# Placement of the distance-16 pair features (rounded and residual parts) in the `tail` operand of the CIN kernel

A Trainium2 kernel in raw Bass, reviewed for correctness before it was run.

## The reference

~~~python
import numpy as np
import jax
import jax.numpy as jnp
def _softmax(x, axis=-1):
    return jax.nn.softmax(x, axis=axis)
def _gelu(x):
    return jax.nn.gelu(x, approximate=True)
def _silu(x):
    return jax.nn.silu(x)
def _sigmoid(x):
    return jax.nn.sigmoid(x)
def _layernorm(x, axis=-1, eps=1e-05):
    m = jnp.mean(x, axis=axis, keepdims=True)
    v = jnp.var(x, axis=axis, keepdims=True)
    return (x - m) / jnp.sqrt(v + eps)
def _scatter_add(tgt, idx, src, axis=0):
    return tgt.at[idx].add(src)
def _segment_sum(src, seg, n):
    return jax.ops.segment_sum(src, seg, n)
kernel_name = 'mk_rec_standalone_d1_rec_r8_3d0e9f'
def setup_inputs(seed: int=0):
    np.random.seed(seed)
    _w = jnp.asarray
    def _rec_inputs():
        import jax
        import jax.numpy as jnp
        _rk = jax.random.key(seed)
        r_inputs = -0.000520686 + 1.00062 * jax.random.normal(jax.random.fold_in(_rk, 1), (512, 256), jnp.float32)
        return r_inputs
    r_inputs = _rec_inputs()
    def _L0_rec_setup():
        import jax, jax.numpy as jnp
        import numpy as np
        NUM_FIELDS = 32
        EMBED_DIM = 64
        CIN_UNITS = [128, 128, 128]
        BATCH = 1024
        key = jax.random.key(seed)
        ks = jax.random.split(key, 9)
        inputs = jax.random.normal(ks[0], (BATCH, NUM_FIELDS * EMBED_DIM), dtype=jnp.float32)
        W1 = jax.random.normal(ks[1], (CIN_UNITS[0], NUM_FIELDS * NUM_FIELDS), dtype=jnp.float32) * 0.02
        b1 = jax.random.normal(ks[2], (CIN_UNITS[0],), dtype=jnp.float32) * 0.02
        W2 = jax.random.normal(ks[3], (CIN_UNITS[1], NUM_FIELDS * CIN_UNITS[0]), dtype=jnp.float32) * 0.02
        b2 = jax.random.normal(ks[4], (CIN_UNITS[1],), dtype=jnp.float32) * 0.02
        W3 = jax.random.normal(ks[5], (CIN_UNITS[2], NUM_FIELDS * CIN_UNITS[1]), dtype=jnp.float32) * 0.02
        b3 = jax.random.normal(ks[6], (CIN_UNITS[2],), dtype=jnp.float32) * 0.02
        fc_W = jax.random.normal(ks[7], (1, sum(CIN_UNITS)), dtype=jnp.float32) * 0.02
        fc_b = jax.random.normal(ks[8], (1,), dtype=jnp.float32) * 0.02
        return {'inputs': inputs, 'W1': W1, 'b1': b1, 'W2': W2, 'b2': b2, 'W3': W3, 'b3': b3, 'fc_W': fc_W, 'fc_b': fc_b}
    _L0_rec_all = _L0_rec_setup()
    _L0_rec_in = {k: v for k, v in _L0_rec_all.items() if k in ('W1', 'b1', 'W2', 'b2', 'W3', 'b3', 'fc_W', 'fc_b')}
    del _L0_rec_all
    return {'r_inputs': r_inputs, 'L0_rec_W1': _L0_rec_in['W1'], 'L0_rec_b1': _L0_rec_in['b1'], 'L0_rec_W2': _L0_rec_in['W2'], 'L0_rec_b2': _L0_rec_in['b2'], 'L0_rec_W3': _L0_rec_in['W3'], 'L0_rec_b3': _L0_rec_in['b3'], 'L0_rec_fc_W': _L0_rec_in['fc_W'], 'L0_rec_fc_b': _L0_rec_in['fc_b']}
def reference(r_inputs, L0_rec_W1, L0_rec_b1, L0_rec_W2, L0_rec_b2, L0_rec_W3, L0_rec_b3, L0_rec_fc_W, L0_rec_fc_b):
    import jax
    import jax.numpy as jnp
    def _L0_rec_ref(inputs, W1, b1, W2, b2, W3, b3, fc_W, fc_b):
        import jax, jax.numpy as jnp
        import numpy as np
        NUM_FIELDS = 32
        EMBED_DIM = 64
        CIN_UNITS = [128, 128, 128]
        BATCH = 1024
        X0 = inputs.reshape(-1, NUM_FIELDS, EMBED_DIM)
        Xi = X0
        pools = []
        for W, b in ((W1, b1), (W2, b2), (W3, b3)):
            out_ch = W.shape[0]
            m = Xi.shape[1]
            Wr = W.reshape(out_ch, NUM_FIELDS, m)
            Xi = jnp.einsum('bhd,bmd,ohm->bod', X0, Xi, Wr) + b[None, :, None]
            pools.append(Xi.sum(axis=-1))
        concat = jnp.concatenate(pools, axis=-1)
        return concat @ fc_W.T + fc_b
    y = _L0_rec_ref(r_inputs, L0_rec_W1, L0_rec_b1, L0_rec_W2, L0_rec_b2, L0_rec_W3, L0_rec_b3, L0_rec_fc_W, L0_rec_fc_b)
    return y
_drawn_inputs = setup_inputs
def setup_inputs(seed=0):
    import zlib
    import numpy as np
    out = dict(_drawn_inputs(seed))
    spreads = {}
    factors = {}
    for name, (base, spread) in spreads.items():
        noise = np.random.default_rng([zlib.crc32(name.encode()), seed]).standard_normal(out[name].shape)
        drawn = base * np.exp(spread * noise) if base else spread * noise
        out[name] = jnp.asarray(drawn.astype(out[name].dtype))
    for name, factor in factors.items():
        out[name] = (out[name] * factor).astype(out[name].dtype)
    return out
~~~

## The kernel before

This version gave wrong values:

~~~text
output 0 (64, 1): relative error 2.351e-01 (under 2e-2 is asked for); farthest at (47, 0): -3.8009018898010254 for -1.6773189306259155
~~~

~~~python
from contextlib import ExitStack
import concourse.bass as bass
from concourse import mybir
P = 128
B = 64
H = 32
D = 64
M = 128
COLS = B * D
N = 512
CHUNKS = COLS // N
J = P // H
TILES = 4
HALF = H // 2
LAG = 3
FIRST = [0, 0, 3, 2]
STEP = [0, 4, 8, 4]
PAIR = [(0, 1), (1, 2), (3, 2), (0, 3)]
PITCH = H + HALF
TURN = FIRST[3] + STEP[3] * (J - 1)
TURN_B = TURN + STEP[2] + 7
S_LEN = (H + TURN) * PITCH + H + TURN_B
ROWS = TILES * P + 3 * HALF + 3 * H
def cin_kernel(nc, x2, w1, w2, w3, vecs, fc_b, out):
    f32 = mybir.dt.float32
    f32r = mybir.dt.float32r
    ALU = mybir.AluOpType
    ACT = mybir.ActivationFunctionType
    AX = mybir.AxisListType
    ctx = ExitStack()
    with ctx:
        def sb(name, shape, dt=f32):
            return ctx.enter_context(nc.sbuf_tensor(name, shape, dt))
        def pb(name, shape):
            return ctx.enter_context(nc.psum_tensor(name, shape, f32))
        def sem(name):
            return ctx.enter_context(nc.semaphore(name))
        early = ExitStack()
        def early_sb(name, shape, dt=f32):
            return early.enter_context(nc.sbuf_tensor(name, shape, dt))
        early_sb("features_of_chunks_0_to_3", [P, CHUNKS // 2 * 2 * TILES * N])
        w3_sb = early_sb("w3_sb", [P, H * M])
        w1_sb = early_sb("w1_sb", [P, H * H])
        xb16 = early_sb("xb16", [P, N])
        xp = early_sb("xp", [P, D // 4, B])
        xp_hi = early_sb("xp_hi", [P, D // 4 * B], f32r)
        xp_lo = early_sb("xp_lo", [P, D // 4 * B], f32r)
        w2_sb = early_sb("w2_sb", [P, H * M])
        s_sb = early_sb("s_sb", [P, S_LEN])
        a_sb = early_sb("a_sb", [P, H, H + 1])
        gap = CHUNKS * 2 * TILES * N - (CHUNKS // 2 * 2 * TILES * N + 2 * H * M + H * H + N
                                        + 3 * (D // 4 * B) + (S_LEN + 7) // 8 * 8 + H * (H + 1))
        early_sb("gap_and_x1_of_chunks_0_to_3", [P, gap + CHUNKS // 2 * N])
        xa16 = early_sb("xa16", [P, N])
        z16 = early_sb("z16", [P, N])
        z16_hi = early_sb("z16_hi", [P, N], f32r)
        z16_lo = early_sb("z16_lo", [P, N], f32r)
        early.close()
        feat = sb("feat", [P, CHUNKS, 2, TILES, N], f32r)
        x1 = sb("x1", [P, CHUNKS, N])
        tail = sb("tail", [3 * HALF, CHUNKS, N], f32r)
        lin = sb("lin", [3 * H, CHUNKS, N], f32r)
        rep = sb("rep", [P, 2, 4, N])
        w1_hi = sb("w1_hi", [P, TILES, M], f32r)
        w1_lo = sb("w1_lo", [P, TILES, M], f32r)
        w1_tail = sb("w1_tail", [3 * HALF, M], f32r)
        a_hi = sb("a_hi", [P, TILES, M], f32r)
        a_lo = sb("a_lo", [P, TILES, M], f32r)
        a_tail = sb("a_tail", [3 * HALF, M], f32r)
        c_w = sb("c_w", [3 * H, M], f32r)
        ident = sb("ident", [P, P])
        vec = sb("vec", [P, 6])
        b23 = sb("b23", [P, 2])
        v_sb = sb("v_sb", [P, H + 1])
        v_rep = sb("v_rep", [P, H, 4])
        rows_sb = sb("rows_sb", [P, ROWS])
        q_sb = sb("q_sb", [P, 1])
        ones = sb("ones", [P, 1])
        xsum = sb("xsum", [P, B])
        total = sb("total", [P, 2, B])
        y_sb = sb("y_sb", [1, B])
        fcb_sb = sb("fcb_sb", [1, 1])
        z_ps = pb("z_ps", [P, TILES, N])
        x1_ps = pb("x1_ps", [P, N])
        a_ps = [pb("a_ps0", [P, N]), pb("a_ps1", [P, N])]
        misc_ps = pb("misc_ps", [P, N])
        A_ROWS = 11
        a_parts = [(a_ps[0], 0, 11), (a_ps[1], 11, 22), (misc_ps, 22, 32)]
        q_ps = misc_ps[:, 500:501]
        y_ps = misc_ps[0:1, 0:B]
        rep_in = [[sem(f"rep_in{i}_{r}") for r in range(4)] for i in range(2)]
        vec_in, w1_in, x16_in, xp_in = sem("vec_in"), sem("w1_in"), sem("x16_in"), sem("xp_in")
        w3_in = [sem("w3_in0"), sem("w3_in1")]
        w2_in = [sem("w2_in0"), sem("w2_in1")]
        tail_in, lin_lo_in, out_done = sem("tail_in"), sem("lin_lo_in"), sem("out_done")
        z_done, hi_done, lo_done = sem("z_done"), sem("hi_done"), sem("lo_done")
        z16_done, hi16_done, lo16_done = sem("z16_done"), sem("hi16_done"), sem("lo16_done")
        xp_hi_done, xp_lo_done, lin_hi_done = sem("xp_hi_done"), sem("xp_lo_done"), sem("lin_hi_done")
        ident_done, ones_done, b23_done = sem("ident_done"), sem("ones_done"), sem("b23_done")
        s_main, s_ext, rows_done = sem("s_main"), sem("s_ext"), sem("rows_done")
        wt_ready, wt_hi, wt_lo = sem("wt_ready"), sem("wt_hi"), sem("wt_lo")
        v_ready, v_saved, a_ready, a_saved = sem("v_ready"), sem("v_saved"), sem("a_ready"), sem("a_saved")
        q_ready, q_saved = sem("q_ready"), sem("q_saved")
        x1_ready, x1_saved = sem("x1_ready"), sem("x1_saved")
        b_ready, prod_done, xsum_done = sem("b_ready"), sem("prod_done"), sem("xsum_done")
        acc_done, total_done, y_ready, y_done = sem("acc_done"), sem("total_done"), sem("y_ready"), sem("y_done")
        def custom(t, offset, dims):
            full = t[:] if len(t.shape) == 2 else None
            return bass.AP(full.tensor, offset, [list(full.ap[0])] + dims)
        def features_free(engine, c):
            if c == CHUNKS // 2:
                engine.wait_ge(v_ready, 1)
            if c == CHUNKS // 2 + 1:
                engine.wait_ge(s_main, 1)
                engine.wait_ge(s_ext, 3)
                engine.wait_ge(z16_done, 1)
                engine.wait_ge(xp_lo_done, 1)
                engine.wait_ge(xsum_done, 4)
                engine.wait_ge(lin_lo_in, 16)
            if c == CHUNKS // 2 + 2:
                engine.wait_ge(a_ready, 3)
            if c == CHUNKS // 2 + 3:
                engine.wait_ge(s_main, 2)
                engine.wait_ge(s_ext, 6)
                engine.wait_ge(rows_done, 11)
        block = ctx.enter_context(nc.Block())
        @block.sync
        def _(sp):
            def load_replicas(c):
                for r in (0, 1, 2, 3):
                    if c >= 2 and r == 0:
                        sp.wait_ge(z_done, TILES * (c - 1))
                        sp.wait_ge(lin_hi_done, c - 1)
                    src = bass.AP(x2.tensor, FIRST[r] * COLS + c * N,
                                  [[STEP[r] * COLS, J], [COLS, H], [1, N]])
                    sp.dma_start(rep[:, c % 2, r, :], src).then_inc(rep_in[c % 2][r], 16)
            load_replicas(0)
            sp.dma_start(w1_sb[:, :], w1).then_inc(w1_in, 16)
            sp.dma_start(vec[:, :], vecs).then_inc(vec_in, 16)
            sp.dma_start(fcb_sb[:, :], fc_b).then_inc(vec_in, 16)
            sp.dma_start(xa16[:, :], x2[0:HALF, :].rearrange("h (c n) -> (h c) n", n=N)).then_inc(x16_in, 16)
            sp.dma_start(xb16[:, :], x2[HALF:H, :].rearrange("h (c n) -> (h c) n", n=N)).then_inc(x16_in, 16)
            hw = H * M // 2
            sp.dma_start(w3_sb[:, 0:hw], w3[:, 0:hw]).then_inc(w3_in[0], 16)
            load_replicas(1)
            sp.dma_start(w3_sb[:, hw:], w3[:, hw:]).then_inc(w3_in[1], 16)
            sp.dma_start(xp[:, :, :].rearrange("p d b -> p (d b)"),
                         x2[0:H, :].rearrange("h (c n) -> (h c) n", c=4)).then_inc(xp_in, 16)
            sp.dma_start(w2_sb[:, 0:hw], w2[:, 0:hw]).then_inc(w2_in[0], 16)
            for row, part, done in ((0, z16_hi, hi16_done), (1, z16_hi, hi16_done), (2, z16_lo, lo16_done)):
                sp.wait_ge(done, 1)
                sp.dma_start(tail[row * HALF:(row + 1) * HALF, :, :].bitcast(f32),
                             part[:, :].bitcast(f32)).then_inc(tail_in, 16)
            load_replicas(2)
            sp.dma_start(w2_sb[:, hw:], w2[:, hw:]).then_inc(w2_in[1], 16)
            sp.wait_ge(xp_lo_done, 1)
            sp.dma_start(lin[2 * H:3 * H, :, :].rearrange("h c n -> h (c n)").bitcast(f32),
                         xp_lo[:, :].bitcast(f32)).then_inc(lin_lo_in, 16)
            for c in range(3, CHUNKS):
                load_replicas(c)
            sp.wait_ge(y_done, 1)
            sp.dma_start(out, y_sb[:, :]).then_inc(out_done, 16)
            sp.wait_ge(out_done, 16)
        @block.gpsimd
        def _(pool):
            nc.gpsimd.memset(ident[:, :], 0.0).then_inc(ident_done, 1)
            nc.gpsimd.memset(ones[:, :], 1.0).then_inc(ones_done, 1)
            pool.wait_ge(ident_done, 1)
            nc.gpsimd.affine_select(out=ident[:, :], in_=ident[:, :], compare_op=ALU.not_equal, fill=1.0,
                                    base=0, pattern=[[-1, P]], channel_multiplier=1).then_inc(ident_done, 1)
            pool.wait_ge(vec_in, 32)
            nc.gpsimd.tensor_scalar(b23[:, :], vec[:, 1:3], float(D), 0.0, ALU.mult, ALU.add).then_inc(b23_done, 1)
            pool.wait_ge(xp_in, 16)
            pool.wait_ge(xp_hi_done, 1)
            pool.wait_ge(xp_lo_done, 1)
            n = D // 4
            steps = 0
            while n > 1:
                n //= 2
                if steps:
                    pool.wait_ge(xsum_done, steps)
                dst = xp[:, 0:n, :] if n > 1 else xsum[:, :].rearrange("p (n b) -> p n b", n=1)
                nc.gpsimd.tensor_tensor(dst, xp[:, 0:n, :], xp[:, n:2 * n, :], ALU.add).then_inc(xsum_done, 1)
                steps += 1
            for c in range(1, CHUNKS - 1):
                pool.wait_ge(prod_done, c + 1)
                if c > 1:
                    pool.wait_ge(acc_done, c - 1)
                nc.gpsimd.tensor_tensor(x1[:, 0, :], x1[:, 0, :], x1[:, c, :], ALU.add).then_inc(acc_done, 1)
        @block.scalar
        def _(act):
            def copy(dst, src):
                return nc.scalar.activation(dst, src, ACT.Copy)
            def hi(n):
                c, k = divmod(n, TILES)
                if k == 0:
                    features_free(act, c)
                act.wait_ge(z_done, n + 1)
                copy(feat[:, c, 0, k, :], z_ps[:, k, :]).then_inc(hi_done, 1)
            def lin_hi(c):
                act.wait_ge(rep_in[c % 2][0], 16 * (c // 2 + 1))
                copy(lin[0:2 * H, c, :], rep[0:2 * H, c % 2, 0, :]).then_inc(lin_hi_done, 1)
            def save_x1(c):
                if c == 0:
                    act.wait_ge(vec_in, 32)
                if c == CHUNKS // 2:
                    act.wait_ge(lo16_done, 1)
                    act.wait_ge(tail_in, 48)
                act.wait_ge(x1_ready, c + 1)
                nc.scalar.activation(x1[:, c, :], x1_ps[:, :], ACT.Identity, bias=vec[:, 0:1]).then_inc(x1_saved, 1)
            def extend(n):
                act.wait_ge(s_main, n + 1)
                main = s_sb[:, 0:H * PITCH].rearrange("p (a b) -> p a b", b=PITCH)
                copy(custom(s_sb, H * PITCH + H, [[PITCH, TURN], [1, TURN_B]]), main[:, 0:TURN, 0:TURN_B]).then_inc(s_ext, 1)
                copy(main[:, :, H:PITCH], main[:, :, 0:HALF]).then_inc(s_ext, 1)
                diag = custom(w1_sb, 0, [[H + 1, H]]) if n == 0 else bass.AP(
                    a_sb[:, :, :].tensor, 0, [list(a_sb[:, :, :].ap[0]), [H + 2, H]])
                act.wait_ge(s_ext, 3 * n + 2)
                copy(custom(s_sb, 0, [[PITCH + 1, H]]), diag).then_inc(s_ext, 1)
                act.wait_ge(s_ext, 3 * n + 3)
                if n == 1:
                    act.wait_ge(wt_ready, 1)
                for k, (left, right) in enumerate(PAIR):
                    lead = FIRST[right] - FIRST[left]
                    src = custom(s_sb, FIRST[left] * (PITCH + 1) + lead,
                                 [[STEP[left] * PITCH + STEP[right], J], [PITCH + 1, H]])
                    copy(rows_sb[:, k * P:(k + 1) * P].rearrange("p (j h) -> p j h", h=H), src).then_inc(rows_done, 1)
                at = TILES * P
                copy(rows_sb[:, at:at + 3 * HALF].rearrange("p (r h) -> p r h", h=HALF),
                     custom(s_sb, HALF, [[0, 3], [PITCH + 1, HALF]])).then_inc(rows_done, 1)
                if n == 1:
                    copy(rows_sb[:, at + 3 * HALF:ROWS].rearrange("p (r h) -> p r h", h=H),
                         bass.AP(a_sb[:, :, :].tensor, H, [list(a_sb[:, :, :].ap[0]), [0, 3], [H + 1, H]])
                         ).then_inc(rows_done, 1)
            def weights_hi(n):
                main, tl = (w1_hi, w1_tail) if n == 0 else (a_hi, a_tail)
                act.wait_ge(wt_ready, n + 1)
                copy(main[:, :, :], a_ps[0][:, :].rearrange("p (k m) -> p k m", m=M)).then_inc(wt_hi, 1)
                copy(tl[:, :], a_ps[1][0:3 * HALF, 0:M]).then_inc(wt_hi, 1)
                if n == 1:
                    copy(c_w[:, :], a_ps[1][0:3 * H, M:2 * M]).then_inc(wt_hi, 1)
            def save_v():
                act.wait_ge(vec_in, 32)
                copy(v_sb[:, H:H + 1], vec[:, 4:5]).then_inc(v_saved, 1)
                act.wait_ge(v_ready, 1)
                copy(v_sb[:, 0:H], misc_ps[:, 0:H]).then_inc(v_saved, 1)
                copy(v_rep[:, :, :], misc_ps[:, 0:H].rearrange("p (h r) -> p h r", r=1).to_broadcast(
                    [P, H, 4])).then_inc(v_saved, 1)
            def save_q():
                act.wait_ge(q_ready, 1)
                copy(q_sb[:, :], q_ps).then_inc(q_saved, 1)
            def save_a():
                for i, (bank, h0, h1) in enumerate(a_parts):
                    act.wait_ge(a_ready, i + 1)
                    copy(a_sb[:, h0:h1, :], bank[:, 0:(h1 - h0) * (H + 1)].rearrange(
                        "p (h g) -> p h g", g=H + 1)).then_inc(a_saved, 1)
            def hi16():
                act.wait_ge(z16_done, 1)
                copy(z16_hi[:, :], z16[:, :]).then_inc(hi16_done, 1)
            def xp_split():
                act.wait_ge(xp_in, 16)
                copy(xp_hi[:, :], xp[:, :, :].rearrange("p d b -> p (d b)")).then_inc(xp_hi_done, 1)
            extra = {0: [lambda: extend(0)], 1: [hi16], 2: [lambda: weights_hi(0)],
                     3: [lambda: lin_hi(0)], 4: [xp_split, save_v], 5: [lambda: save_x1(0)],
                     7: [lambda: lin_hi(1), save_q], 9: [lambda: save_x1(1)], 11: [lambda: lin_hi(2)],
                     12: [save_a], 13: [lambda: extend(1)], 14: [lambda: weights_hi(1)],
                     15: [lambda: save_x1(2), lambda: lin_hi(3)]}
            for c in range(4, CHUNKS):
                extra.setdefault(TILES * c + 3, []).append(lambda c=c: lin_hi(c))
            for c in range(3, CHUNKS):
                extra.setdefault(TILES * c + 5, []).append(lambda c=c: save_x1(c))
            for n in range(TILES * CHUNKS):
                hi(n)
                for f in extra.get(n, []):
                    f()
            for n in sorted(extra):
                if n >= TILES * CHUNKS:
                    for f in extra[n]:
                        f()
        @block.vector
        def _(dve):
            def pairs(n):
                c, k = divmod(n, TILES)
                left, right = PAIR[k]
                for r in (left, right):
                    dve.wait_ge(rep_in[c % 2][r], 16 * (c // 2 + 1))
                if n >= TILES:
                    dve.wait_ge(hi_done, n - TILES + 1)
                    dve.wait_ge(lo_done, n - TILES + 1)
                nc.vector.tensor_tensor(z_ps[:, k, :], rep[:, c % 2, left, :], rep[:, c % 2, right, :],
                                        ALU.mult).then_inc(z_done, 1)
            def lo(n):
                c, k = divmod(n, TILES)
                if k == 0:
                    features_free(dve, c)
                dve.wait_ge(z_done, n + 1)
                dve.wait_ge(hi_done, n + 1)
                nc.vector.tensor_tensor(feat[:, c, 1, k, :], z_ps[:, k, :], feat[:, c, 0, k, :].bitcast(f32),
                                        ALU.subtract).then_inc(lo_done, 1)
            def symmetric(n):
                if n == 0:
                    dve.wait_ge(w1_in, 16)
                    src = w1_sb[:, :].rearrange("p (a b) -> p a b", b=H)
                else:
                    dve.wait_ge(a_saved, 3)
                    dve.wait_ge(wt_ready, 1)
                    src = a_sb[:, :, 0:H]
                nc.vector.tensor_tensor(s_sb[:, 0:H * PITCH].rearrange("p (a b) -> p a b", b=PITCH)[:, :, 0:H],
                                        src, src.rearrange("p a b -> p b a"), ALU.add).then_inc(s_main, 1)
            def weights_lo(n):
                main, main_lo, tl = (w1_hi, w1_lo, w1_tail) if n == 0 else (a_hi, a_lo, a_tail)
                dve.wait_ge(wt_hi, 2 if n == 0 else 5)
                nc.vector.tensor_tensor(main_lo[:, :, :], a_ps[0][:, :].rearrange("p (k m) -> p k m", m=M),
                                        main[:, :, :].bitcast(f32), ALU.subtract).then_inc(wt_lo, 1)
                rows = slice(2 * HALF, 3 * HALF)
                nc.vector.tensor_tensor(tl[rows, :], a_ps[1][rows, 0:M], tl[rows, :].bitcast(f32),
                                        ALU.subtract).then_inc(wt_lo, 1)
                if n == 1:
                    rows = slice(H, 2 * H)
                    nc.vector.tensor_tensor(c_w[rows, :], a_ps[1][rows, M:2 * M], c_w[rows, :].bitcast(f32),
                                            ALU.subtract).then_inc(wt_lo, 1)
            def pairs16():
                dve.wait_ge(x16_in, 32)
                nc.vector.tensor_tensor(z16[:, :], xa16[:, :], xb16[:, :], ALU.mult).then_inc(z16_done, 1)
            def lo16():
                dve.wait_ge(z16_done, 1)
                dve.wait_ge(hi16_done, 1)
                nc.vector.tensor_tensor(z16_lo[:, :], z16[:, :], z16_hi[:, :].bitcast(f32),
                                        ALU.subtract).then_inc(lo16_done, 1)
            def xp_lo_part():
                dve.wait_ge(xp_in, 16)
                dve.wait_ge(xp_hi_done, 1)
                nc.vector.tensor_tensor(xp_lo[:, :], xp[:, :, :].rearrange("p d b -> p (d b)"),
                                        xp_hi[:, :].bitcast(f32), ALU.subtract).then_inc(xp_lo_done, 1)
            def product(c):
                dve.wait_ge(x1_saved, c + 1)
                dve.wait_ge(b_ready, c + 1)
                nc.vector.scalar_tensor_tensor(out=x1[:, c, :], in0=a_ps[c % 2][:, :], scalar=vec[:, 3:4],
                                               in1=x1[:, c, :], op0=ALU.add, op1=ALU.mult).then_inc(prod_done, 1)
            extra = {0: [lambda: symmetric(0), pairs16], 2: [lo16, lambda: weights_lo(0)], 5: [xp_lo_part],
                     13: [lambda: symmetric(1)], 15: [lambda: weights_lo(1)]}
            for c in range(CHUNKS):
                extra.setdefault(20 + 4 * c, []).append(lambda c=c: product(c))
            last = TILES * CHUNKS
            pairs(0)
            pairs(1)
            for n in range(last):
                if n + 2 < last:
                    pairs(n + 2)
                for f in (extra.get(n, []) if n < 1 else []):
                    f()
                lo(n)
                for f in (extra.get(n, []) if n >= 1 else []):
                    f()
            for n in sorted(extra):
                if n >= last:
                    for f in extra[n]:
                        f()
            dve.wait_ge(prod_done, CHUNKS)
            nc.vector.tensor_reduce(total[:, 1, :], x1[:, CHUNKS - 1, :].rearrange("p (d b) -> p b d", b=B),
                                    axis=AX.X, op=ALU.add).then_inc(total_done, 1)
            dve.wait_ge(acc_done, CHUNKS - 2)
            nc.vector.tensor_reduce(total[:, 0, :], x1[:, 0, :].rearrange("p (d b) -> p b d", b=B),
                                    axis=AX.X, op=ALU.add).then_inc(total_done, 1)
            dve.wait_ge(y_ready, 1)
            nc.vector.tensor_scalar(y_sb[:, :], y_ps, fcb_sb[:, 0:1], 0.0, ALU.add, ALU.add).then_inc(y_done, 1)
        @block.tensor
        def _(pe):
            def transposes(n):
                if n == 0:
                    pe.wait_ge(ident_done, 2)
                pe.wait_ge(rows_done, (5, 11)[n])
                if n == 1:
                    pe.wait_ge(a_saved, 3)
                for k in range(TILES):
                    nc.tensor.transpose(a_ps[0][:, k * M:(k + 1) * M], rows_sb[:, k * P:(k + 1) * P], ident[:, :])
                at = TILES * P
                last = nc.tensor.transpose(a_ps[1][0:3 * HALF, 0:M], rows_sb[:, at:at + 3 * HALF], ident[:, :])
                if n == 1:
                    last = nc.tensor.transpose(a_ps[1][0:3 * H, M:2 * M], rows_sb[:, at + 3 * HALF:ROWS], ident[:, :])
                last.then_inc(wt_ready, 1)
            def terms(bank, c, w_hi, w_lo, w_tail, linear):
                for k in range(TILES):
                    pe.wait_ge(hi_done, TILES * c + k + 1)
                    nc.tensor.matmul(bank, w_hi[:, k, :], feat[:, c, 0, k, :], start=(k == 0), stop=False)
                    nc.tensor.matmul(bank, w_lo[:, k, :], feat[:, c, 0, k, :], start=False, stop=False)
                    pe.wait_ge(lo_done, TILES * c + k + 1)
                    nc.tensor.matmul(bank, w_hi[:, k, :], feat[:, c, 1, k, :], start=False, stop=False)
                if linear:
                    nc.tensor.matmul(bank, c_w[:, :], lin[:, c, :], start=False, stop=False)
                return nc.tensor.matmul(bank, w_tail[:, :], tail[:, c, :], start=False, stop=True)
            def x1_product(c):
                if c == 0:
                    pe.wait_ge(wt_lo, 2)
                    pe.wait_ge(tail_in, 48)
                else:
                    pe.wait_ge(x1_saved, c)
                terms(x1_ps[:, :], c, w1_hi, w1_lo, w1_tail, False).then_inc(x1_ready, 1)
            def a_product(c):
                if c == 0:
                    pe.wait_ge(wt_lo, 5)
                    pe.wait_ge(lin_lo_in, 16)
                if c >= 2:
                    pe.wait_ge(prod_done, c - 1)
                pe.wait_ge(lin_hi_done, c + 1)
                terms(a_ps[c % 2][:, :], c, a_hi, a_lo, a_tail, True).then_inc(b_ready, 1)
            def v_product():
                for h in range(H):
                    if h % (H // 2) == 0:
                        pe.wait_ge(w3_in[h // (H // 2)], 16)
                    last = nc.tensor.matmul(misc_ps[:, h:h + 1], w3_sb[:, h * M:(h + 1) * M], vec[:, 5:6],
                                            start=True, stop=True)
                last.then_inc(v_ready, 1)
            def q_product():
                pe.wait_ge(v_saved, 3)
                nc.tensor.matmul(q_ps, v_rep[:, :, :].rearrange("p h r -> p (h r)"), vec[:, 1:2], start=True, stop=True).then_inc(q_ready, 1)
            def weight_product():
                pe.wait_ge(q_saved, 1)
                pe.wait_ge(wt_lo, 2)
                for bank, h0, h1 in a_parts:
                    for h in range(h0, h1):
                        if h % (H // 2) == 0:
                            pe.wait_ge(w2_in[h // (H // 2)], 16)
                        at = (h - h0) * (H + 1)
                        last = nc.tensor.matmul(bank[:, at:at + H + 1], w2_sb[:, h * M:(h + 1) * M],
                                                v_sb[:, :], start=True, stop=True)
                    last.then_inc(a_ready, 1)
            transposes(0)
            pe.wait_ge(vec_in, 32)
            x1_product(0)
            v_product()
            q_product()
            x1_product(1)
            weight_product()
            x1_product(2)
            transposes(1)
            for c in range(CHUNKS):
                a_product(c)
                if c + LAG < CHUNKS:
                    x1_product(c + LAG)
                if c == CHUNKS - 2:
                    pe.wait_ge(b23_done, 1)
                    pe.wait_ge(xsum_done, 4)
                    for i in range(2):
                        fc = custom(vec, 4 + i, [[0, B]])
                        nc.tensor.matmul(y_ps, b23[:, i:i + 1], fc, start=(i == 0), stop=False)
                    nc.tensor.matmul(y_ps, q_sb[:, :], xsum[:, :], start=False, stop=False)
            pe.wait_ge(ones_done, 1)
            for i in (1, 0):
                pe.wait_ge(total_done, 2 - i)
                last = nc.tensor.matmul(y_ps, ones[:, :], total[:, i, :], start=False, stop=(i == 0))
            last.then_inc(y_ready, 1)
def kernel(**inputs):
    import numpy as np
    import concourse.bacc as bacc
    from concourse import mybir as _mybir
    from concourse.bass_utils import run_bass_kernel_spmd
    x = np.ascontiguousarray(inputs["r_inputs"]).reshape(B, H, D).transpose(1, 2, 0).reshape(H, COLS)
    vectors = [inputs["L0_rec_b1"], inputs["L0_rec_b2"], inputs["L0_rec_b3"]]
    vectors += list(np.asarray(inputs["L0_rec_fc_W"]).reshape(3, M))
    arrays = {
        "x2": np.ascontiguousarray(np.concatenate([x, x], axis=0)),
        "w1": np.ascontiguousarray(inputs["L0_rec_W1"]),
        "w2": np.ascontiguousarray(inputs["L0_rec_W2"]),
        "w3": np.ascontiguousarray(inputs["L0_rec_W3"]),
        "vecs": np.ascontiguousarray(np.stack([np.asarray(v) for v in vectors], axis=1)),
        "fc_b": np.ascontiguousarray(np.asarray(inputs["L0_rec_fc_b"]).reshape(1, 1)),
    }
    nc = bacc.Bacc("TRN2", target_bir_lowering=False, num_devices=1)
    args = [nc.dram_tensor(n, a.shape, _mybir.dt.from_np(a.dtype), kind="ExternalInput").ap()
            for n, a in arrays.items()]
    args.append(nc.dram_tensor("y", (1, B), _mybir.dt.float32, kind="ExternalOutput").ap())
    cin_kernel(nc, *args)
    r = run_bass_kernel_spmd(nc, [arrays], core_ids=[0])
    return r.results[0]["y"].reshape(B, 1)
~~~

## The change

The products x[h]·x[h+16] do not fit the four full feature tiles, so they go through a separate 48-row contraction that stacks three partial products of a hi/lo float32r split. The change rearranges which of the three 16-row blocks of `tail` receive `z16_hi` and which receives `z16_lo`. Each block of data should meet its block of `w1_tail` and `a_tail`, so that the sum is hi·hi + hi·lo + lo·hi. The order of waits and the number of transfers on the sync queue stay as they were.

~~~diff
--- before.py
+++ after.py
@@ -146,9 +146,9 @@
             sp.dma_start(w3_sb[:, hw:], w3[:, hw:]).then_inc(w3_in[1], 16)
             sp.dma_start(xp[:, :, :].rearrange("p d b -> p (d b)"),
                          x2[0:H, :].rearrange("h (c n) -> (h c) n", c=4)).then_inc(xp_in, 16)
             sp.dma_start(w2_sb[:, 0:hw], w2[:, 0:hw]).then_inc(w2_in[0], 16)
-            for row, part, done in ((0, z16_hi, hi16_done), (1, z16_hi, hi16_done), (2, z16_lo, lo16_done)):
+            for row, part, done in ((0, z16_hi, hi16_done), (2, z16_hi, hi16_done), (1, z16_lo, lo16_done)):
                 sp.wait_ge(done, 1)
                 sp.dma_start(tail[row * HALF:(row + 1) * HALF, :, :].bitcast(f32),
                              part[:, :].bitcast(f32)).then_inc(tail_in, 16)
             load_replicas(2)
~~~

## The check

The check is the build for the chip, then a run in the instruction-level simulator with its race detector on. The run must end, and the outputs must be finite and agree with the reference within bounds. The ways it can end:

A. it passes
B. a data race: two accesses to the same memory (SBUF, PSUM or DRAM) that nothing orders, a PSUM bank conflict among them
C. a semaphore race: a wait that different increments can meet, or an increment or clear that is not ordered with a wait and can change what the wait sees
D. deadlock or hang: instructions wait on each other for ever, whether the build finds the cycle, the simulator stops, or the run times out
E. NaN or inf turns up in an output or on the way
F. wrong values: finite, but they differ from the reference by more than the check allows
G. a read of memory that was never written or still holds another tile's data, or an access out of bounds
H. the build refuses the kernel: no space, an operand or instruction that the hardware rules do not allow, or a check of the builder such as low-precision accumulation
I. the chip stops the program with an error

## The review, before the run

**The changed loop.** The tuples are now `(0, z16_hi)`, `(2, z16_hi)`, `(1, z16_lo)`. `tail` therefore holds hi in rows 0–15, lo in rows 16–31 and hi in rows 32–47.

On the weight side, `rows_sb` repeats S[h, h+16] three times through `[[0, 3], [PITCH + 1, HALF]]`. `weights_hi` rounds all 48 rows into `tl`. `weights_lo` replaces only `slice(2 * HALF, 3 * HALF)` with the residual, so the weights are hi, hi, lo.

The sum is now w_hi·z_hi + w_hi·z_lo + w_lo·z_hi, which is the wanted one. The old placement gave 2·w_hi·z_hi + w_lo·z_lo, doubling 16 of the 528 features.

**Does that account for the old error?** Doubling 16/528 of the variance gives about 17% error in x1 and in the quadratic part of the second factor. Weighting the quadratic, cubic and quartic parts of y gives roughly 0.2 overall. The reported 0.235 fits, so no second fault is needed. The remaining algebra still has to be checked.

**Main features.** The pair distances are 4j, 3+4j, 1+4j and 2+4j for j = 0..3, which covers 0..15 once each with 32 values of h. The tail adds distance 16, for 528 in all.
- The largest row of x2 read is 3+24+31 = 58, below 64.
- The weight lookup uses offset a·48+b with the same a and b.
- For a < 32, b reaches at most 46, inside PITCH.
- For a ≥ 32 the index is at most 13 by 26, inside the 14 by 29 copied block.
- The undoubled diagonal is written only at (h, h), and distance 0 reads only there.

**Linear rows.** `c_w` is hi, lo, hi, because `slice(H, 2 * H)` gets the residual. `lin` is x_hi, x_hi, x_lo. These match.

**Folding of W3 and W2.** `misc_ps[:, h]` gives V[m,h]. `weight_product` gives A[p,g,h], with fc2 as the 33rd column. The diagonal step H+2 over a pitch of 33 is right. The constants D·b2·fc2 and D·b3·fc3, and q·xsum with four replicas of each h, match the `(h c)` layout of `xp`. `fc_b` is added last.

**Semaphores.** Each iteration still does `sp.wait_ge(done, 1)` in the order hi16, hi16, lo16. Three transfers add 16 each to `tail_in`, and both consumers wait for 48, the full total. The DMA page of the Trainium skill says only the full count means that all data has landed, and no partial count is used here. Later waits on the queue keep their places, so no new cycle can arise.

**Buffers.**
- The three destinations are disjoint and cover rows 0–47, so nothing is read unwritten.
- `x1_product(0)` waits for `tail_in` 48, and `tail` is never rewritten.
- `z16_hi` and `z16_lo` overlay x1 chunks 4 to 7. `save_x1(4)` waits for `lo16_done` and `tail_in` 48 before writing there.
- Sources and sizes are unchanged: 128×512 elements into 16×8×512, with (h c) order on both sides.

**PSUM and reuse elsewhere.** Bank use, `prod_done`, `z_done`, `features_free` and the accumulation groups are untouched. The previous version reached the value comparison with the same ordering. A destination row offset changes none of that.

**Build.** The DMA destinations start at partitions 0, 32 and 16, the same set as before. Matmul operand shapes are the same.

**Numerics.** The dropped lo·lo term is the product of two rounding residuals, far under 2e-2. Both factors use the same three-term scheme, and fp32 accumulation in PSUM is ample.

**Least trusted place.** The block order of `tail` against `weights_lo` deserves the least trust, since nothing checks it but the final values. It agrees for both n = 0 and n = 1, because both weight tails are built the same way.

Chances: A 95%, B 1%, C 0.5%, D 0.5%, E 0.5%, F 2%, G 0.2%, H 0.2%, I 0.1%.

Forecast: A

## The result

The version passed the check.

## Why

**The block pairing.** The riskiest place is the match between the three 16-row blocks of `tail` and the three blocks of `w1_tail` and `a_tail`.
- `weights_hi` fills all 48 weight rows with rounded values.
- `weights_lo` then replaces only `rows = slice(2 * HALF, 3 * HALF)`, so the weight blocks are hi, hi, lo.
- The loop `for row, part, done in ((0, z16_hi, hi16_done), (2, z16_hi, hi16_done), (1, z16_lo, lo16_done)):` makes the data blocks hi, lo, hi.
- The contraction is therefore w_hi·z_hi + w_hi·z_lo + w_lo·z_hi. Each distance-16 product counts once, and only lo·lo is dropped.

**The earlier version.** It had data blocks hi, hi, lo against the same weights, which gives 2·w_hi·z_hi + w_lo·z_lo. That doubles 16 of the 32·16 + 16 = 528 features, in both `x1_product` and `a_product`. It failed with `relative error 2.351e-01`. The two versions differ only in this tuple list, and the second passes, so the pairing decided the earlier failure.

**Which semaphore guards which source.** Each tuple carries its own `done`. Had block 1 been written as `z16_lo` with `hi16_done`, the DMA could have read `z16_lo` while `lo16` was still to write it, because `lo16` itself waits on `hi16_done`. The list keeps `lo16_done` beside `z16_lo`.

**Counts on `tail_in`.** Three transfers add 16 each, 48 in all. `x1_product(0)` has `pe.wait_ge(tail_in, 48)`, the full total. A wait of 32 could have been met with parts of more than one block still in flight, since the three transfers share the semaphore. "DMA: Bandwidth & Descriptors" of the Trainium skill says that only the full count means all the data has landed.

**Reuse of the sources.** By the sizes given, the early buffers put `xa16`, `z16`, `z16_hi` and `z16_lo` under `x1` chunks 4, 5, 6 and 7. `save_x1(4)` waits for `lo16_done` and `act.wait_ge(tail_in, 48)`, so the transfers have ended before any of those chunks is written. The destination blocks are disjoint, cover rows 0 to 47, and are never rewritten.

**No new cycle.** The waits on the sync queue still run hi16, hi16, lo16, and what follows them is unchanged. Only the destination row offsets moved.

**Another pairing that must not be combined with this one.** Keeping the old data order and moving the residual in `weights_lo` to the middle block would also pair correctly on paper. It was not run, and its VectorE subtraction would start at partition 16, a start that no compute instruction in the printed code uses, so whether the build accepts it is not shown. Doing both would give hi, lo, hi on both sides, which again counts hi·hi twice.

**What the evidence does not settle.** The new relative error is not printed, so the margin under 2e-2 is unknown. The pass shows firmly that hi·hi is counted once. It says little about the two residual terms, since a version without them was not run and might also stay within the bound. Their correctness rests on reading the code. That 0.235 is the exact size to expect from the doubling was not worked out either.

## On a chip

Nothing shown tells whether float32r matmuls on a chip round the hi and lo parts as the simulator does. The skill's PSUM page says colliding engine accesses to one bank and quadrant raise an error, and that colliding reads mostly return wrong data; the code orders these with semaphores and the race detector accepted that, but no chip run is shown.

## The review in hindsight

The forecast was right, and one step decided it. The review wrote out the block order on both sides, "hi in rows 0–15, lo in rows 16–31 and hi in rows 32–47" against weights "hi, hi, lo", and expanded the sum for the new and the old placement. It then went on through the pair distances, the symmetric table, the linear rows and the weight folding, instead of taking the repair of one visible fault as proof that nothing else was wrong.

Two statements are looser than the rest. "The reported 0.235 fits, so no second fault is needed" rests on a rough weighting whose steps are not given; a match of that kind could have hidden a smaller second error, and it was the later check of the algebra that carried the weight. The review also says `z16_hi` and `z16_lo` overlay `x1` chunks 4 to 7; by the sizes they lie under chunks 6 and 7, while `xa16` and `z16` lie under 4 and 5. The wait it quoted covers all four, so the conclusion stands.

## What to carry to other kernels

When a split product is stacked along the contraction axis, write the block order of both operands side by side and expand the sum; the main term must appear exactly once and each cross term once. After a change of order on either side, expand the sum again against the other side as it then stands. When a transfer list pairs a source with a semaphore, check that each source still carries a semaphore that covers its own writer, and that a consumer of all the blocks waits for the full total of their transfers. A pass at a loose bound speaks for the main term to within that bound, and shows less about the small correction terms.
